# A change to a kernel

A Trainium2 kernel in raw Bass. Each change is traced through the code before it is run; then its result is given, and at the end why.

## The inputs

From the reference program:

~~~python
kernel_name = 'mk_gnn_preln_d2_gnn_r8_c65a3f'
~~~

The reference program's inputs, by name, type and shape:

~~~text
x: float32 [12500, 128]
src: int32 [212500]
dst: int32 [212500]
edge_attr_128: float32 [212500, 128]
L0_gnn_W: float32 [128, 128]
L0_gnn_a: float32 [4, 64]
L1_gnn_W_weight: float32 [384, 128]
L1_gnn_b_weight: float32 [128]
L1_gnn_W_gate: float32 [384, 128]
L1_gnn_b_gate: float32 [128]
~~~

## The kernel

This version passes the check below. Parts that the changes do not touch are left out, as marked.

~~~python
from contextlib import ExitStack
import concourse.bass as bass
from concourse import mybir
P = 128
F = 128
HEADS, HD = 4, 32
J = 8
GE = J * P
U = 4
V = 8
C = 4
PN = 128
# ... lines 13 to 16 left out
B = 32
# ... lines 18 to 20 left out
FAR = -8.0
H = P // 2
# ... lines 23 to 26 left out
AX = mybir.AxisListType
# ... lines 28 to 30 left out
def gnn_kernel(nc, x, src, dst, edge_attr, W, a, W_weight, b_weight, W_gate, b_gate, out):
    N, E = x.shape[0], src.shape[0]
    G = -(-E // (GE * U)) * U
    PAD = N + P
    PAD_SRC = -(-N // P) * P
    FULL, REST = E // GE, E % GE
# ... lines 37 to 41 left out
    GU, GV = G // U, G // V
    GC = G + U
# ... lines 44 to 49 left out
    with ExitStack() as ctx:
        def sb(name, shape, dt=F32):
            return ctx.enter_context(nc.sbuf_tensor(name, shape, dt))
        def sem(name):
            return ctx.enter_context(nc.semaphore(name))
        def sems(name, n):
            return [sem(f"{name}{i}") for i in range(n)]
# ... lines 57 to 60 left out
        x1 = dram("x1", [N + P, F])
# ... lines 62 to 64 left out
        table_a = dram("table_a", [N + P, 2 * F])
        table_b = dram("table_b", [N + P, 2 * F])
        parts = dram("parts", [(G + 1) * GE, YW])
        iota_n = sb("iota_n", [P, P])
        iota_p = sb("iota_p", [P, 1])
        iota_b = sb("iota_b", [P, 2, B, J], BF16)
        iota_m = sb("iota_m", [P, 4, B])
        place = sb("place", [P, KH])
        dump = sb("dump", [P, J])
# ... lines 74 to 80 stand in the diff
        zeros = sb("zeros", [P, 2 * F])
        masks = sb("masks", [P, B], I32)
        middle = sb("middle", [P, 1])
        eps = sb("eps", [P, 1])
        less_three = sb("less_three", [P, 1])
        tail = sb("tail", [P, 4, YW])
        w0 = sb("w0", [P, F])
        a_diag = sb("a_diag", [P, 2 * HEADS])
        w0t = sb("w0t", [P, TW + HEADS])
# ... lines 90 to 92 left out
        bias = sb("bias", [P, 2 * F])
# ... lines 94 to 97 left out
        pos = sb("pos", [P, GC, J])
        ends = sb("ends", [P, 4])
        base = sb("base", [P, G + 1])
# ... lines 101 to 105 left out
        win_i = sb("win_i", [P, G + 1], I32)
# ... lines 107 to 112 left out
        start_src = sb("start_src", [P, KH])
        win_src = sb("win_src", [P, KH])
        win_src_i = sb("win_src_i", [P, KH], I32)
# ... lines 116 to 126 stand in the diff
        std = sb("std", [P, XU, C])
        rstd = sb("rstd", [P, XU, C])
# ... lines 129 to 132 left out
        sd0 = sb("sd0", [P, XU, C, 3, HEADS], BF16)
        sd_rest = sb("sd_rest", [P, XU, C, HEADS])
# ... lines 135 to 147 left out
        lin = sb("lin", [P, J, HEADS])
        dst_score = sb("dst_score", [P, J, HEADS])
        to_edge = sb("to_edge", [P, 2, GE])
        to_node = sb("to_node", [P, 2, GE])
        msg = sb("msg", [P, 2, GE])
        x1w = sb("x1w", [P, F])
# ... lines 154 to 164 stand in the diff
        to_edge_b = to_edge[:, 0, :].bitcast(BF16)[:, 0:GE]
        ab = rows[:].rearrange("p s j f -> p s (j f)")[:, :, 0:2 * C * 2 * F].rearrange(
            "p s (h c f) -> p s h c f", h=2, c=C)
        flat_gat = gat[:].rearrange("p s f -> p (s f)")
        eat = flat_gat[:, 0:4 * 4 * P].rearrange("p (r h n) -> p r h n", r=2, h=2)
# ... lines 170 to 175 stand in the diff
        table_of = [h % 4 for h in range(2 * V)]
        near = hot[:, :, 0:J * H].rearrange("p s (a n u) -> p s a n u", a=2, n=H)
        iota_h = hot[:, 0, J * H:J * H + J // 2 * H].rearrange("p (n u) -> p n u", n=H)
        back = hot[:, 1, J * H:J * H + U * J].rearrange("p (s j) -> p s j", s=U)
        ids = t0[:].rearrange("p s c f -> p (s c f)")[:, 0:2 * GE].bitcast(I32).rearrange("p (c e) -> p c e", c=2)
        rel_rows = tail[:].rearrange("p c f -> p (c f)")[:, 0:GE].bitcast(BF16).rearrange("p (c e) -> p c e", c=2)
        def prep_int(k):
            return rows[:, k].rearrange("p j f -> p (j f)")[:, 0:2 * GE].bitcast(I32).rearrange(
# ... lines 184 to 192 left out
        consts, weights, w_ps, w_sb = sem("consts"), sem("weights"), sem("w_ps"), sem("w_sb")
        edges_in = sem("edges_in")
        prep_dve, prep_diag, prep_ps = sem("prep_dve"), sem("prep_diag"), sem("prep_ps")
        real_up, turned, idx_up = sem("real_up"), sem("turned"), sem("idx_up")
# ... lines 197 to 199 left out
        windows_known = sem("windows_known")
        tails = sem("tails")
        x_in = sems("x_in", XU)
        x_copied, t_stored = sem("x_copied"), sems("t_stored", XU)
        node_dve, node_var, node_std, node_xn = sem("node_dve"), sem("node_var"), sem("node_std"), sem("node_xn")
        node_rstd, node_scales, node_xd = sem("node_rstd"), sem("node_scales"), sem("node_xd")
        node_tp, node_ht, node_ps, half_up = sem("node_tp"), sem("node_ht"), sem("node_ps"), sem("half_up")
        node_out, scores_dve, scores_up = sem("node_out"), sem("scores_dve"), sem("scores_up")
        a_first, a_second, b_first, b_second = sem("a_first"), sem("a_second"), sem("b_first"), sem("b_second")
        nodes_done = sem("nodes_done")
        past_waits = sem("past_waits")
        pass_dve = sems("pass_dve", 3)
        pass_go, pass_done = sems("pass_go", 3), sems("pass_done", 3)
        rel_up, ids_in = sems("rel_up", 2), sem("ids_in")
        spread_up, to_edge_up = sems("spread_up", 2), sems("to_edge_up", 2)
        slot_up, msgs0, expanded = sem("slot_up"), sem("msgs0"), sem("expanded")
        gathered, sdw_in = sems("gathered", V), sems("sdw_in", U)
        dve0, to_node0 = sem("dve0"), sem("to_node0")
        acc_up, copied0 = sem("acc_up"), sem("copied0")
        x1_in, x1_st = sem("x1_in"), sem("x1_st")
# ... lines 220 to 227 stand in the diff
        placed = sems("placed", U)
        all_placed = sem("all_placed")
        rows_in, aw_in = sems("rows_in", U), sems("aw_in", U)
        back_up, near_up, to_node2, to_edge_ps, to_edge2 = sem("back_up"), sem("near_up"), sem("to_node2"), sem("to_edge_ps"), sem("to_edge2")
        z2_up, pre_up, acts, m_up = sem("z2_up"), sem("pre_up"), sem("acts"), sem("m_up")
        sum_up, copied2 = sem("sum_up"), sem("copied2")
        zeroed, added, sums_added = sem("zeroed"), sems("added", 4), sem("sums_added")
        both_in, out_st, both_added = sems("both_in", 6), sems("out_st", 6), sem("both_added")
        late_added = sem("late_added")
# ... lines 237 to 251 left out
        def sums_c(k):
            at = (to_node, to_edge, msg, xt, t0, hot)[k % 6]
            at = at[:].rearrange({3: "p a b -> p (a b)", 4: "p a b c -> p (a b c)"}[len(at.shape)])
            return (at.bitcast(F32) if k % 6 == 5 else at)[:, 0:LC]
        def sums_d(k):
            at = (srcf, dstf, src_i, pos, key, xn)[k % 6]
            at = at[:].rearrange({3: "p a b -> p (a b)", 4: "p a b c -> p (a b c)"}[len(at.shape)])
# ... lines 259 to 265 left out
        def _(sp):
# ... lines 267 to 377 left out
            with sp.Fori(0, passes2) as w:
                sp.wait_ge(pass_go[2], w + 1)
                sp.sem_inc(past_waits, 1)
                with sp.Fori(0, GU) as i:
                    for s in range(U):
                        sp.wait_ge(pre_up, 2 * (U * (w * GU + i) + s + 1))
                        load_rows(U * i + s, s)
                        for side in range(2):
                            first = sp.value_load(win_src_i[0:1, bass.ds(2 * (U * i + s) + side, 1)], min_val=0, max_val=N)
# ... lines 387 to 403 left out
        def _(pool):
            step = [0]
            def const(ins):
                step[0] += 1
                ins.then_inc(consts, 1)
                pool.wait_ge(consts, step[0])
# ... lines 410 to 425 left out
            const(nc.gpsimd.iota(dump_k[:], [[P, J]], base=G * GE - MIDDLE, channel_multiplier=1,
                                 allow_small_or_imprecise_dtypes=True))
            const(nc.gpsimd.iota(iota_m[:], [[0, 4], [1, B]], base=0, channel_multiplier=0,
                                 allow_small_or_imprecise_dtypes=True))
            const(nc.gpsimd.iota(iota_u, [[0, B], [1, J]], base=0, channel_multiplier=0,
                                 allow_small_or_imprecise_dtypes=True))
            const(nc.gpsimd.affine_select(out=ident[:], in_=ones[:], pattern=[[-1, P]], compare_op=ALU.is_equal,
                                          fill=0.0, base=0, channel_multiplier=1))
            const(nc.gpsimd.affine_select(out=before_3[:], in_=ones[0:B, :].rearrange("p (r n) -> p r n", r=4),
# ... lines 435 to 442 stand in the diff
            const(nc.gpsimd.memset(zeros[:], 0.0))
            for at, n, mask, less in ((0, B, LOW - 1, LOW // 2), (B, B, 0x3FFFF - (LOW - 1), MIDDLE), (2 * B, 2 * B, 0, 0)):
                const(nc.gpsimd.memset(masks[at:at + n, :], mask))
                const(nc.gpsimd.memset(middle[at:at + n, :], float(less)))
            const(nc.gpsimd.memset(tail[:], 0.0))
            const(nc.gpsimd.memset(tail[:, :, 2 * F:2 * F + 1], float(PAD_SRC)))
            const(nc.gpsimd.memset(dstf[:, G:GC, :], float(PAD)))
# ... lines 450 to 455 left out
            for s in range(XU):
                at = N + P // XU * s
                for table, empty, done in ((score_dst, zeros[:].bitcast(BF16)[0:P // XU, 0:3 * HEADS], t_stored),
                                           (table_b, zeros[0:P // XU, :], t_stored)):
                    pool.dma_start(table[at:at + P // XU, :], empty).then_inc(done[s], 16)
            pool.dma_start(table_a[N:N + P, :], zeros[:]).then_inc(tails, 16)
            pool.dma_start(x1[N:N + P, :], zeros[:, 0:F]).then_inc(tails, 16)
# ... lines 463 to 465 left out
            for k in range(4):
                at = E + k * per
# ... lines 468 to 538 left out
            with pool.Fori(0, passes2) as w:
                pool.wait_ge(pass_go[2], w + 1)
                pool.sem_inc(past_waits, 1)
                with pool.Fori(0, GV) as i:
                    turn = pool.snap(w * GV + i)
                    for s in range(V):
                        q = V * turn + s
                        first = [pool.value_load(win_src_i[0:1, bass.ds(2 * (V * i + s) + a, 1)], min_val=0, max_val=N)
# ... lines 547 to 559 left out
        def _(pe):
# ... lines 561 to 566 left out
            for k, (g0, n) in enumerate(CH):
                for s in range(2):
                    pe.wait_ge(real_up, 2 * k + s + 1)
                    for j in range(J):
                        mmi = pe.transpose(ps[:, 4 * k + 2 * s + j // 4, (j % 4) * P:(j % 4) * P + n],
# ... lines 572 to 574 left out
            def node_turned(layer, t, s):
# ... lines 576 to 580 left out
                for c in range(C):
                    mmi = pe.transpose(tp[:, c * PN:(c + 1) * PN], xn[0:PN, s, c, :], ident[0:PN, 0:PN])
                mmi.then_inc(node_tp, 1)
            def node_products(layer, t, s):
# ... lines 585 to 589 left out
                for c in range(C):
# ... lines 591 to 593 left out
                    mmi = pe.matmul(ps[0:PN, c, 0:width], ht[:, s % 2, c * PN:(c + 1) * PN], wt[:, 0:width],
                                    start=True, stop=True)
                    if layer == 1 and c % 2 == 1:
                        mmi.then_inc(half_up, 1)
                if layer == 0:
                    mmi.then_inc(node_ps, 1)
            def limits():
                pe.wait_ge(prep_diag, 1)
                for c in range(4):
                    mmi = pe.matmul(ps[:, 4 + c // 2, (c % 2) * P:(c % 2) * P + P], ones[:], diag[:, c, :],
                                    start=True, stop=True)
                mmi.then_inc(prep_ps, 1)
            def nodes(layer):
# ... lines 607 to 612 left out
                with pe.Fori(0, T // XU - (1 - layer)) as i:
                    for s in range(XU):
                        t = XU * (i + 1 - layer) + s
# ... lines 616 to 627 stand in the diff
            pe.matmul(ps[:, 0, :], zero_b[:, 0:P], zero_b[:, 0:2 * 2 * F], start=True, stop=False)
            with pe.Fori(0, GU) as i:
                for s in range(U):
                    pe.wait_ge(hist_hot, U * i + s + 1)
                    for h in range(2):
                        mmi = pe.matmul(ps[:, 0, 2 * F * h:2 * F * (h + 1)],
                                        hot_r[:, s, 0, B // 2 * h:B // 2 * (h + 1), :].rearrange("p b u -> p (b u)"),
                                        hot_r[:, s, 2].rearrange("p b u -> p (b u)"), start=False, stop=False,
                                        skip_group_check=True)
                    mmi.then_inc(hist_ps, 1)
            pe.matmul(ps[:, 0, :], zero_b[:, 0:P], zero_b[:, 0:2 * 2 * F], start=False, stop=True).then_inc(hist_ps, 1)
            pe.wait_ge(hist_up, 1)
            for h in range(2):
                mmi = pe.matmul(ps[:, 1, 0:B], same[:, h, :], hist[:, h, :], start=(h == 0), stop=(h == 1))
            mmi.then_inc(total_ps, 1)
            pe.wait_ge(first_up, 1)
            pe.matmul(ps[:, 0, 0:1], before_3[:].rearrange("p r n -> p (r n)"), total[0:B, 1, B - 1:B], start=True,
                      stop=True).then_inc(first_ps, 1)
            pe.wait_ge(counted_up, 1)
# ... lines 647 to 659 stand in the diff
                    twice = hot_j[:, s, j].rearrange("p r b -> p (r b)")
                    pe.transpose(turned_b[:, j, :], twice, ident_b[:]).then_inc(turned_ps, 1)
                    mmi = pe.matmul(ps[:, 7, j * B:J * B], twice,
                                    hot_j[:, s, j, 2, :].unsqueeze(1).to_broadcast([P, J - j, B]),
                                    start=(j == 0), stop=(j == J - 1), skip_group_check=True)
                mmi.then_inc(counts_ps, 1)
            def sum_messages(s, q):
# ... lines 667 to 707 stand in the diff
                    turn = pe.snap(w * GU + i + 1)
                    for s in range(U):
                        by_dst_step(s, U * turn + s, i + 1, turn, w, False)
                q = w * G + G
# ... lines 712 to 724 stand in the diff
            def turn_edges(s, q, turn):
                pe.wait_ge(ea_in[s], 32 * (turn + 1))
                for h in range(2):
                    pe.wait_ge(ea_t, 2 * q + h + 1)
                    for j in range(4 * h, 4 * h + 4):
                        mmi = pe.transpose(ps[:, 2 + h, (j % 4) * P:(j % 4 + 1) * P],
                                           ea[:, s, j * F:(j + 1) * F], ident[:])
# ... lines 732 to 738 stand in the diff
                    pe.wait_ge(part_up, 4 * q + k + 1)
                    for j in range(2 * k, 2 * k + 2):
# ... lines 741 to 743 left out
                        mmi = pe.matmul(z, to_edge[:, s % 2, j * P:(j + 1) * P], nodes_w[:, s, :],
                                        start=False, stop=True)
                    mmi.then_inc(z1_up, 1)
# ... lines 747 to 753 stand in the diff
                    for s in range(U):
                        q = U * turn + s
                        turn_edges((s + 1) % U, q + 1, turn if s < U - 1 else turn + 1)
                        edge_products(s, q, q + w, i, turn)
                turn = pe.snap(w * GU + GU - 1)
# ... lines 759 to 764 left out
            def turn_over(s, q):
                pe.wait_ge(to_node2, q + 1)
                for u in range(J // 2):
                    mmi = pe.transpose(turned_near(s)[:, u * P:(u + 1) * P],
                                       near[:, s, :, :, u].rearrange("p a n -> p (a n)"), ident_b[:])
                mmi.then_inc(to_edge_ps, 1)
            def add_sources(s, q, turn):
                pe.wait_ge(to_edge2, q + 1)
                pe.wait_ge(aw_in[s], 32 * (turn + 1))
                for u in range(J // 2):
                    if u % 2 == 0:
                        pe.wait_ge(pre_up, 2 * (U - 1) + 2 * q + u // 2 + 1)
                    for a in range(2):
                        mmi = pe.matmul(ps[:, 4 + u // 2 * 2 + a, (u % 2) * 2 * F:(u % 2 + 1) * 2 * F],
# ... lines 779 to 782 left out
            def sum_rows(s, q):
# ... lines 784 to 786 left out
                for u in range(J // 2):
                    for a in range(2):
                        at = (u // 2 * 4 + 2 * a + u % 2) * F
                        mmi = pe.matmul(ps[a * H:(a + 1) * H, 2 + a, 0:F], by_src[:, s, u, a, :],
# ... lines 791 to 809 left out
        def _(act):
# ... lines 811 to 822 left out
            act.sem_inc(copied0, 2)
            act.sem_inc(node_xn, XU)
            act.sem_inc(copied2, 2)
            act.sem_inc(x1_st, 16)
            act.sem_inc(node_out, 1)
# ... lines 828 to 833 stand in the diff
                    for s, to in enumerate((srcf, dstf)):
                        act.wait_ge(turned, 2 * k + s + 1)
                        for h in range(2):
                            nc.scalar.activation(
                                to[:, g0:g0 + n, 4 * h:4 * h + 4].rearrange("p g j -> p j g"),
                                ps[:, 4 * k + 2 * s + h, :].rearrange("p (j g) -> p j g", j=4)[:, :, 0:n],
                                ACT.Copy).then_inc(idx_up, 1)
            def root(n, s):
                act.wait_ge(node_var, n + 1)
                nc.scalar.activation(std[0:PN, s, :], mv[0:PN, s, :, 1], ACT.Sqrt,
                                     bias=eps[0:PN, :]).then_inc(node_std, 1)
            def normalise(n, s):
                act.wait_ge(node_scales, n + 1)
                for c in range(C // 2, C):
                    ins = nc.scalar.activation(xn[0:PN, s, c, :], xt[0:PN, s, c, :], ACT.Identity,
                                               scale=rstd[0:PN, s, c:c + 1], bias=shifts[0:PN, s, c:c + 1])
                ins.then_inc(node_xn, 1)
            def turned_out(layer, t, s):
                act.wait_ge(node_tp, t + layer * T + 1)
                nc.scalar.activation(ht[:, s % 2], tp[:, 0:NT], ACT.Relu).then_inc(node_ht, 1)
# ... lines 854 to 867 left out
            def nodes(layer):
# ... lines 869 to 882 left out
                with act.Fori(0, T // XU - 1) as i:
# ... lines 884 to 888 left out
            nodes(0)
            act.wait_ge(x_copied, 16 * LAST)
# ... lines 891 to 918 stand in the diff
            def evict_turned(s, q):
                for h in range(2):
                    act.wait_ge(ea_tp, 2 * q + h + 1)
                    nc.scalar.activation(eat[:, s % 2, h, :], ps[:, 2 + h, :], ACT.Copy).then_inc(ea_t, 1)
            def evict_rows(s, q, turn):
                act.wait_ge(placed[s], 16 * J * turn + 32)
                for k in range(4):
                    act.wait_ge(z1_up, 4 * U + 4 * q + k + 1)
                    nc.scalar.activation(rows[:, s, 2 * k:2 * k + 2, 0:2 * F],
                                         ps[:, 4 + k, :].rearrange("p (j f) -> p j f", j=2),
                                         ACT.Copy).then_inc(part_up, 1)
# ... lines 930 to 959 left out
            def count_back(s, g, round):
                act.wait_ge(rows_in[s], 16 * round + 16)
                for a in range(2):
                    ins = nc.scalar.activation(back[:, s, 4 * a:4 * a + 4],
# ... lines 964 to 1000 left out
            act.sem_inc(past_waits, 1)
# ... lines 1002 to 1007 left out
        @block.vector
        def _(dve):
# ... lines 1010 to 1015 stand in the diff
            dve.sem_inc(z2_up, 8)
            dve.sem_inc(m_up, 2)
# ... lines 1018 to 1024 left out
            def link(ins):
                step[0] += 1
                ins.then_inc(prep_dve, 1)
# ... lines 1028 to 1030 left out
            nc.vector.tensor_copy(w0t[:, F:TW + HEADS], ps[:, 1, 0:2 * HEADS]).then_inc(w_sb, 1)
            nc.vector.tensor_copy(bias[:], ps[:, 2, 0:2 * F]).then_inc(w_sb, 1)
# ... lines 1033 to 1068 left out
            def take_stats(layer, t, i, s):
                n = t + layer * T
                dve.wait_ge(x_in[s], 16 * (i + slot_rounds(s, layer) + 1))
                for c in range(C):
                    ins = nc.vector.bn_stats(stats[0:PN, s, c, :], xt[0:PN, s, c, :])
# ... lines 1074 to 1076 left out
                for c in range(C):
                    ins = nc.vector.bn_aggr(mv[0:PN, s, c, :], stats[0:PN, s, c, :])
# ... lines 1079 to 1139 left out
            def windows(phase, w, done):
                to, to_i, at, step = (win_src, win_src_i, start_src, H) if phase == 2 else (win, win_i, start, P)
                ops = 3 if phase == 2 else 7
                dve.wait_ge(pass_done[phase], done)
                nc.vector.tensor_scalar(to[:], at[:], float(N), None, ALU.min).then_inc(pass_dve[phase], 1)
                if phase < 2:
                    nc.vector.tensor_scalar(win_row[:], start_row[:], float(N), None, ALU.min).then_inc(
                        pass_dve[phase], 1)
                dve.wait_ge(pass_dve[phase], ops * w + (1 if phase == 2 else 2))
                nc.vector.tensor_copy(to_i[:], to[:]).then_inc(pass_dve[phase], 1)
                nc.vector.tensor_scalar(at[:], at[:], float(step), None, ALU.add).then_inc(pass_dve[phase], 1)
                if phase < 2:
                    nc.vector.tensor_scalar(start_row[:], start_row[:], float(step), None, ALU.add).then_inc(
                        pass_dve[phase], 1)
                    for c in range(2):
                        nc.vector.tensor_scalar(
                            rel_rows[:, c, :].rearrange("g (j p) -> g j p", j=J),
                            ids[:, c, :].rearrange("g (p j) -> g j p", j=J), win_row[:, c:c + 1], None,
                            ALU.subtract).then_inc(pass_dve[phase], 1)
                dve.wait_ge(pass_dve[phase], ops * w + ops)
                dve.sem_inc(pass_go[phase], 1)
            def relative(phase, of_edges, g, s):
                nc.vector.tensor_scalar(rel[:, s % U, :], of_edges, win[:, bass.ds(g, 1)], None, ALU.subtract).then_inc(
                    rel_up[phase], 1)
# ... lines 1164 to 1169 stand in the diff
                                               rel[:, s % U, :].unsqueeze(2).to_broadcast([P, J, P]), ALU.is_equal)
            def dst_of(g):
                return dstf[:, bass.ds(g, 1), :].rearrange("p g j -> p (g j)")
            def next_gather(s, g):
                nc.vector.tensor_copy(sidx[:, s, :], src_i[:, bass.ds(g, 1), :].rearrange(
# ... lines 1175 to 1212 left out
            at, d = 1, 1
            while d < B:
                link(nc.vector.tensor_copy(total[:, 3 - at, 0:d], total[:, at, 0:d]))
                link(nc.vector.tensor_tensor(total[:, 3 - at, d:B], total[:, at, d:B], total[:, at, 0:B - d], ALU.add))
                at, d = 3 - at, 2 * d
# ... lines 1218 to 1225 left out
            for r in range(4):
                ins = nc.vector.tensor_copy(ends_of[r * B:(r + 1) * B, :],
# ... lines 1228 to 1244 left out
            passes = dve.value_load(passes_i[0:1, 0, 2:3], min_val=1, max_val=WINDOWS)
            passes2 = dve.value_load(passes_i[0:1, 1, 2:3], min_val=1, max_val=2 * WINDOWS)
            link(nc.vector.tensor_copy(start[:], base[:]))
            dve.wait_ge(ids_in, 48)
            for c in range(2):
                link(nc.vector.tensor_reduce(base_row[:, c:c + 1], ids[:, c, :], AX.X, ALU.min))
            link(nc.vector.tensor_copy(start_row[:], base_row[:]))
# ... lines 1252 to 1261 stand in the diff
                nc.vector.tensor_tensor(run[:, 1:J + 1, :], ps[:, 7, 0:J * B].rearrange("p (j b) -> p j b", j=J),
                                        run[:, 0:1, :].to_broadcast([P, J, B]), ALU.add).then_inc(run_dve, 1)
                dve.wait_ge(run_dve, 3 * q + w + 2)
# ... lines 1265 to 1278 stand in the diff
                dve.wait_ge(dve0, 3 * q + 2)
                nc.vector.scalar_tensor_tensor(att, lin[:], SLOPE, lin[:], ALU.mult, ALU.max).then_inc(dve0, 1)
                dve.wait_ge(dve0, 3 * q + 3)
                nc.vector.tensor_tensor(
                    msg[:, s % 2, :].rearrange("p (j h d) -> p j h d", j=J, h=HEADS),
                    row[:, :, 0:F].rearrange("p j (h d) -> p j h d", h=HEADS),
                    att.unsqueeze(3).to_broadcast([P, J, HEADS, HD]), ALU.mult).then_inc(msgs0, 1)
# ... lines 1286 to 1315 stand in the diff
                windows(0, w, 2 * w + 1)
                nc.vector.tensor_copy(run[:, 0, :], run0[:]).then_inc(run_dve, 1)
                relative(0, dst_of(0), 0, 0)
                for v in range(V):
                    by_dst_step(v, w * G + v, v, w * GV, w, True)
                with dve.Fori(0, GV - 1) as i:
                    turn = dve.snap(w * GV + i + 1)
# ... lines 1323 to 1339 stand in the diff
            with dve.Fori(0, passes) as w:
                windows(1, w, w + 1)
                relative(1, dst_of(0), 0, 0)
                dve.wait_ge(spread_up[1], w * G + w + 1)
                by_node(to_edge[:, 0, :]).then_inc(to_edge_up[1], 1)
                dve.wait_ge(nodes_done, 2)
                with dve.Fori(0, GU) as i:
                    turn = dve.snap(w * GU + i)
                    for s in range(U):
# ... lines 1349 to 1351 left out
                        at = rel[:, s, :]
                        dve.wait_ge(rel_up[1], f + 1)
                        nc.vector.tensor_scalar(above[:], at, 0.0, None, ALU.is_ge).then_inc(dve1, 1)
                        dve.wait_ge(to_edge_up[1], f + 1)
                        nc.vector.tensor_tensor(shift[:], pos[:, bass.ds(g, 1), :].rearrange("p g j -> p (g j)"),
                                                dump_k[:], ALU.subtract).then_inc(dve1, 1)
# ... lines 1358 to 1436 left out
~~~

## The check

Each version is built for the chip and then run in the instruction-level simulator with its race detector on. The run must end, and the outputs must be finite and agree with the reference within bounds. A version can fail by a data race, a semaphore race, a deadlock, NaN or inf, wrong values, a read of memory that it has not written, or a refusal by the build. The simulator fills memory that was never written with NaN and refuses most reads of bytes that still belong to an earlier tile.

## Change 1, to the kernel above

~~~diff
--- before.py
+++ after.py
@@ -74,7 +74,7 @@
         dump_k = sb("dump_k", [P, J])
         ident = sb("ident", [P, P])
         ident_b = sb("ident_b", [P, P], BF16)
-        before_b = sb("before_b", [P, 4, P], BF16)
+        before_b = sb("before_b", [P, 3, P + B], BF16)
         before_3 = sb("before_3", [B, 4, B])
         ones = sb("ones", [P, P])
         ones_b = sb("ones_b", [P, B], BF16)
@@ -116,11 +116,9 @@
         run0 = sb("run0", [P, B], I32)
         run = sb("run", [P, J + 1, B], I32)
         run_parts = sb("run_parts", [P, J, B], I32)
-        digits = sb("digits", [P, 2, J, B], BF16)
         hot = sb("hot", [P, U, 4 * B * J], BF16)
-        hot_t = sb("hot_t", [P, 2, J, P], BF16)
-        earlier = sb("earlier", [P, J, P], BF16)
-        picked = sb("picked", [P, J, B])
+        hot_t = sb("hot_t", [P, 2, J, P + B], BF16)
+        picked = sb("picked", [P, 2, J, B + 1])
         xt = sb("xt", [P, XU, C, F])
         stats = sb("stats", [P, XU, C, 6])
         mv = sb("mv", [P, XU, C, 2])
@@ -154,11 +152,13 @@
         x1o = sb("x1o", [P, F])
         ps = ctx.enter_context(nc.psum_tensor("ps", [P, 8, 512], F32))
         spread = ps[:, 0:2, :]
-        iota_ps = ps[:, 5, 0:P]
-        iota_m_ps = ps[:, 5, P + J * HEADS:P + J * HEADS + 2 * B]
-        att = ps[:, 5, P:P + J * HEADS].rearrange("p (j h) -> p j h", j=J)
+        PLACES = (0, 3, 6, J)
+        sums_ps = ps[:, 1, 0:F]
+        scores_ps = ps[:, 1, F:F + J * 3 * HEADS]
+        iota_ps = ps[:, 6, 0:P]
+        iota_m_ps = ps[:, 6, P:P + 2 * B]
+        att = ps[:, 6, 2 * P:2 * P + J * HEADS].rearrange("p (j h) -> p j h", j=J)
         tp = ps[:, 6, :]
-        SCORES = F + J * B
         turned_b = ps[:, 2, :].bitcast(BF16).rearrange("p (j e) -> p j e", j=J)
         hot_r = hot[:].rearrange("p t (r b j) -> p t r b j", r=4, b=B)
         hot_j = hot[:].rearrange("p t (j r b) -> p t j r b", j=J, r=4)
@@ -170,6 +170,9 @@
         pre = flat_gat[:, 0:2 * J * 2 * F].rearrange("p (r j f) -> p r j f", r=2, j=J)
         sig = ea[:, 0:2, :].rearrange("p r (j f) -> p r j f", j=J)
         by_src = to_node[:].rearrange("p r n -> p (r n)").rearrange("p (s u a n) -> p s u a n", s=U, u=J // 2, a=2)
+        def match(b):
+            return ps[:, 3 + b, 0:(PLACES[b + 1] - PLACES[b]) * (P + B)].rearrange("p (j c) -> p j c", c=P + B)
+        earlier = xt[:].rearrange("p s c f -> p (s c f)").bitcast(BF16)[:, 0:2 * J * P].rearrange("p (r j n) -> p r j n", r=2, j=J)
         def fetched(v):
             return gat[:, v, :] if v < U else rows[:, v - U].rearrange("p j f -> p (j f)")[:, 0:J * TW]
         sums = [xn[:, k % XU, k // XU, :] for k in range(V)]
@@ -220,8 +223,7 @@
         hot_up, turned_ps, turned_sb = sem("hot_up"), sem("turned_ps"), sem("turned_sb")
         counts_ps = sem("counts_ps")
         run_dve, digits_up = sem("run_dve"), sem("digits_up")
-        equal_ps, earlier_up, places_ps, picked_up, pos_up = (
-            sem("equal_ps"), sem("earlier_up"), sem("places_ps"), sem("picked_up"), sem("pos_up"))
+        equal_ps, earlier_up, picked_up, pos_up = sem("equal_ps"), sem("earlier_up"), sem("picked_up"), sem("pos_up")
         ea_in, bw_in = sems("ea_in", U), sems("bw_in", U)
         ea_tp, ea_t, z1_up, part_up = sem("ea_tp"), sem("ea_t"), sem("z1_up"), sem("part_up")
         dve1, sidx_up = sem("dve1"), sem("sidx_up")
@@ -435,8 +437,8 @@
                                           pattern=[[0, 4], [1, B]], compare_op=ALU.is_gt, fill=0.0, base=0,
                                           channel_multiplier=-1))
             const(nc.gpsimd.memset(before_b[:], 0.0))
-            const(nc.gpsimd.affine_select(out=before_b[:], in_=before_b[:], pattern=[[0, 4], [1, P]],
-                                          compare_op=ALU.is_gt, fill=FAR, base=0, channel_multiplier=-1))
+            const(nc.gpsimd.affine_select(out=before_b[:, :, 0:P], in_=before_b[:, :, 0:P], pattern=[[0, 3], [-1, P]],
+                                          compare_op=ALU.is_gt, fill=FAR, base=0, channel_multiplier=1))
             for d in range(2):
                 const(nc.gpsimd.tensor_copy(iota_b[:, d], iota_n[:, 0:B].unsqueeze(2).to_broadcast([P, B, J])))
             const(nc.gpsimd.tensor_copy(ident_b[:], ident[:]))
@@ -616,12 +618,13 @@
                         node_turned(layer, t + 1, (s + 1) % XU)
                         node_products(layer, t, s)
                 node_products(layer, T - 1, 0)
-            def spread_rel(phase, i, s):
+            def spread_half(i, s, h, bank):
                 pick_row = ident_b[:, bass.ds(U // 2 * i + s // 2, 1)].to_broadcast([P, P])
-                for h in range(2):
-                    mmi = pe.matmul(spread[:, h, :], pick_row, rel_rows[:, s % 2, h * GE // 2:(h + 1) * GE // 2],
-                                    start=True, stop=True)
-                mmi.then_inc(spread_up[phase], 1)
+                return pe.matmul(spread[:, bank, :], pick_row, rel_rows[:, s % 2, h * GE // 2:(h + 1) * GE // 2],
+                                 start=True, stop=True)
+            def spread_rel(i, s):
+                spread_half(i, s, 0, 0)
+                spread_half(i, s, 1, 1).then_inc(spread_up[1], 1)
             nodes(0)
             pe.wait_ge(node_out, T + 1)
             zero_b = zeros[:].bitcast(BF16)
@@ -647,13 +650,6 @@
             pe.matmul(ps[:, 2, 0:KH], ones[:], counted[:, 1, :], start=True, stop=True).then_inc(counted_ps, 1)
             pe.wait_ge(windows_known, 2)
             passes = pe.value_load(passes_i[0:1, 0, 2:3], min_val=1, max_val=WINDOWS)
-            def find_places(s, q):
-                pe.wait_ge(earlier_up, 2 * q + 2)
-                for j in range(J):
-                    at = ps[:, 4, F + j * B:F + (j + 1) * B]
-                    pe.matmul(at, hot_t[:, s % 2, j, :], digits[:, s % 2, j, :], start=True, stop=False)
-                    mmi = pe.matmul(at, earlier[:, j, :], ones_b[:], start=False, stop=True)
-                mmi.then_inc(places_ps, 1)
             def turn_keys(s, q):
                 pe.wait_ge(hot_up, q + 1)
                 for j in range(J):
@@ -667,41 +663,43 @@
                 pe.wait_ge(to_node0, q + 1)
                 pe.wait_ge(copied0, q + 2)
                 pe.wait_ge(msgs0, q + 1)
-                out_ps = ps[:, 4, 0:F]
                 for j in range(J):
-                    mmi = pe.matmul(out_ps, to_node[:, s % 2, j * P:(j + 1) * P],
+                    mmi = pe.matmul(sums_ps, to_node[:, s % 2, j * P:(j + 1) * P],
                                     msg[:, s % 2, j * F:(j + 1) * F], start=(j == 0), stop=(j == J - 1))
                 mmi.then_inc(acc_up, 1)
             def match_keys(s, q):
                 pe.wait_ge(turned_sb, 2 * q + 2)
-                for h in range(2):
-                    pe.matmul(ps[:, 3 + 3 * h, :], ident_b[:], before_b[:].rearrange("p t n -> p (t n)"),
-                              start=True, stop=False, skip_group_check=True)
-                    for j in range(4 * h, 4 * h + 4):
-                        mmi = pe.matmul(ps[:, 3 + 3 * h, (j % 4) * P:(j % 4 + 1) * P], hot_t[:, s % 2, j, :],
-                                        hot_t[:, s % 2, j, :], start=False, stop=(j % 4 == 3), skip_group_check=True)
+                pe.wait_ge(earlier_up, 3 * q + 3)
+                pe.wait_ge(picked_up, 2 * q + 2)
+                for b in range(3):
+                    of = range(PLACES[b], PLACES[b + 1])
+                    pe.matmul(match(b), ident_b[:], before_b[:, 0:len(of), :], start=True, stop=False,
+                              skip_group_check=True)
+                    for j in of:
+                        mmi = pe.matmul(match(b)[:, j - of[0], :], hot_t[:, s % 2, j, 0:P], hot_t[:, s % 2, j, :],
+                                        start=False, stop=(j == of[-1]), skip_group_check=True)
                     mmi.then_inc(equal_ps, 1)
             def by_dst_step(s, q, i, turn, w, first):
                 if s > 0 or not first:
                     pe.wait_ge(digits_up, q)
                     turn_keys((s - 1) % U, q - 1)
+                pe.wait_ge(to_edge_up[0], 2 * q + 1)
+                spread_half(i, s, 1, 0).then_inc(spread_up[0], 1)
+                if s > 0 or not first:
                     sum_messages((s - 1) % U, q - 1)
-                    if s > 1 or not first:
-                        pe.wait_ge(picked_up, q)
-                        find_places((s - 2) % U, q - 2)
-                pe.wait_ge(to_edge_up[0], q + 1)
+                if s > 1 or not first:
+                    match_keys((s - 2) % U, q - 2)
+                pe.wait_ge(to_edge_up[0], 2 * q + 2)
                 pe.wait_ge(sdw_in[s], 16 * (turn + 1))
                 for j in range(J):
-                    mmi = pe.matmul(ps[:, 4, SCORES + j * 3 * HEADS:SCORES + (j + 1) * 3 * HEADS],
+                    mmi = pe.matmul(scores_ps[:, j * 3 * HEADS:(j + 1) * 3 * HEADS],
                                     to_edge_b[:, j * P:(j + 1) * P], sdw[:, s, :], start=True, stop=True)
                 mmi.then_inc(expanded, 1)
-                spread_rel(0, i, s + 1)
-                if s > 0 or not first:
-                    match_keys((s - 1) % U, q - 1)
+                spread_half(i, s + 1, 0, 0).then_inc(spread_up[0], 1)
             with pe.Fori(0, passes) as w:
                 pe.wait_ge(pass_go[0], w + 1)
                 pe.sem_inc(past_waits, 1)
-                spread_rel(0, 0, 0)
+                spread_half(0, 0, 0, 0).then_inc(spread_up[0], 1)
                 for s in range(U):
                     by_dst_step(s, w * G + s, 0, w * GU, w, True)
                 with pe.Fori(0, GU - 1) as i:
@@ -712,13 +710,10 @@
                 pe.wait_ge(digits_up, q)
                 turn_keys(U - 1, q - 1)
                 sum_messages(U - 1, q - 1)
-                pe.wait_ge(picked_up, q)
-                find_places(U - 2, q - 2)
+                match_keys(U - 2, q - 2)
+                pe.wait_ge(digits_up, q + 1)
                 match_keys(U - 1, q - 1)
-                pe.wait_ge(digits_up, q + 1)
-                pe.wait_ge(picked_up, q + 1)
                 pe.wait_ge(copied0, q + 2)
-                find_places(U - 1, q - 1)
             nodes(1)
             pe.wait_ge(a_second, 2 * T + 2)
             pe.wait_ge(b_second, 2 * T + 2)
@@ -732,7 +727,7 @@
                     mmi.then_inc(ea_tp, 1)
             def edge_products(s, q, f, i, turn):
                 pe.wait_ge(to_edge_up[1], f + 1)
-                spread_rel(1, i, s + 1)
+                spread_rel(i, s + 1)
                 pe.wait_ge(bw_in[s], 16 * (turn + 1))
                 pe.wait_ge(ea_t, 2 * q + 4)
                 for k in range(4):
@@ -747,7 +742,7 @@
             with pe.Fori(0, passes) as w:
                 pe.wait_ge(pass_go[1], w + 1)
                 pe.sem_inc(past_waits, 1)
-                spread_rel(1, 0, 0)
+                spread_rel(0, 0)
                 turn_edges(0, w * G, w * GU)
                 with pe.Fori(0, GU - 1) as i:
                     turn = pe.snap(w * GU + i)
@@ -828,6 +823,7 @@
             act.sem_inc(a_second, 2)
             act.sem_inc(ea_t, 2)
             act.sem_inc(part_up, 4)
+            act.sem_inc(earlier_up, 3)
             act.wait_ge(consts, N_CONST)
             def ids_out():
                 for k, (g0, n) in enumerate(CH):
@@ -891,28 +887,39 @@
             act.wait_ge(nodes_done, 1)
             act.wait_ge(windows_known, 2)
             passes = act.value_load(passes_i[0:1, 0, 2:3], min_val=1, max_val=WINDOWS)
+            def count_earlier(s, q):
+                for b in range(3):
+                    act.wait_ge(equal_ps, 3 * q + b + 1)
+                    if b == 0:
+                        act.wait_ge(pos_up, q + 1)
+                    for j in range(PLACES[b], PLACES[b + 1]):
+                        ins = nc.scalar.activation(earlier[:, s % 2, j], match(b)[:, j - PLACES[b], 0:P], ACT.Relu,
+                                                   bias=less_three[:], accum_out=picked[:, s % 2, j, B:B + 1])
+                    ins.then_inc(earlier_up, 1)
+            def by_dst_step(s, q, g, first):
+                act.sem_inc(past_waits, 1)
+                start_node = act.value_load(win_i[0:1, bass.ds(g, 1)], min_val=0, max_val=N)
+                for h in range(2):
+                    act.wait_ge(turned_ps, 8 * q + 8)
+                    nc.scalar.activation(hot_t[:, s % 2, 4 * h:4 * h + 4, 0:P], turned_b[:, 4 * h:4 * h + 4, :],
+                                         ACT.Copy).then_inc(turned_sb, 1)
+                act.wait_ge(x1_st, 16 * (q + 1))
+                act.sem_inc(past_waits, 1)
+                act.dma_start(x1w[:], x1[bass.ds(start_node, P), :]).then_inc(x1_in, 16)
+                if s > 0 or not first:
+                    count_earlier((s - 1) % U, q - 1)
+                act.wait_ge(copied0, q + 3)
+                act.dma_start(x1[bass.ds(start_node, P), :], x1o[:]).then_inc(x1_st, 16)
             with act.Fori(0, passes) as w:
                 act.wait_ge(pass_go[0], w + 1)
                 act.sem_inc(past_waits, 1)
-                with act.Fori(0, GU) as i:
-                    turn = act.snap(w * GU + i)
+                for s in range(U):
+                    by_dst_step(s, w * G + s, s, True)
+                with act.Fori(0, GU - 1) as i:
+                    turn = act.snap(w * GU + i + 1)
                     for s in range(U):
-                        q = U * turn + s
-                        act.sem_inc(past_waits, 1)
-                        first = act.value_load(win_i[0:1, bass.ds(U * i + s, 1)], min_val=0, max_val=N)
-                        for h in range(2):
-                            act.wait_ge(turned_ps, 8 * q + 8)
-                            nc.scalar.activation(hot_t[:, s % 2, 4 * h:4 * h + 4, :], turned_b[:, 4 * h:4 * h + 4, :],
-                                                 ACT.Copy).then_inc(turned_sb, 1)
-                        act.wait_ge(x1_st, 16 * (q + 1))
-                        act.sem_inc(past_waits, 1)
-                        act.dma_start(x1w[:], x1[bass.ds(first, P), :]).then_inc(x1_in, 16)
-                        for h in range(2):
-                            act.wait_ge(equal_ps, 2 * q + h + 1)
-                            nc.scalar.activation(earlier[:, 4 * h:4 * h + 4, :].rearrange("p j e -> p (j e)"),
-                                                 ps[:, 3 + 3 * h, :], ACT.Relu, bias=less_three[:]).then_inc(earlier_up, 1)
-                        act.wait_ge(copied0, q + 3)
-                        act.dma_start(x1[bass.ds(first, P), :], x1o[:]).then_inc(x1_st, 16)
+                        by_dst_step(s, U * turn + s, U * i + U + s, False)
+                count_earlier(U - 1, w * G + G - 1)
                 act.wait_ge(x1_st, 16 * (w * G + G + 1))
                 act.sem_inc(pass_done[0], 1)
             nodes(1)
@@ -1010,6 +1017,7 @@
             dve.sem_inc(expanded, U)
             dve.sem_inc(node_xd, XU)
             dve.sem_inc(picked_up, 2)
+            dve.sem_inc(pos_up, 2)
             dve.sem_inc(digits_up, 1)
             dve.sem_inc(z1_up, 4 * U)
             dve.sem_inc(pre_up, 2 * U)
@@ -1164,6 +1172,10 @@
             def by_node(to):
                 return nc.vector.tensor_scalar(to, spread.rearrange("p b n -> p (b n)"), iota_p[:],
                                                None, ALU.is_equal)
+            def half_by_node(q, w, h):
+                dve.wait_ge(spread_up[0], 2 * q + w + h + 1)
+                nc.vector.tensor_scalar(to_edge_b[:, h * GE // 2:(h + 1) * GE // 2], spread[:, 0, :], iota_p[:],
+                                        None, ALU.is_equal).then_inc(to_edge_up[0], 1)
             def by_edge(s, iota):
                 return nc.vector.tensor_tensor(to_node[:, s % 2, :].rearrange("p (j n) -> p j n", j=J),
                                                iota.unsqueeze(1).to_broadcast([P, J, P]),
@@ -1252,10 +1264,15 @@
             link(nc.vector.tensor_copy(iota_ps, iota_n[:]))
             link(nc.vector.tensor_copy(iota_m_ps, iota_m[:, 0:2].rearrange("p r n -> p (r n)")))
             def pick(s, q, g):
-                nc.vector.tensor_tensor(picked[:], ps[:, 4, F:F + J * B].rearrange("p (j b) -> p j b", j=J),
-                                        hot_j[:, s, :, 2, :], ALU.mult).then_inc(picked_up, 1)
-                dve.wait_ge(picked_up, q + 3)
-                nc.vector.tensor_reduce(pos[:, bass.ds(g, 1), :].rearrange("p g j -> p (g j)"), picked[:], AX.X,
+                dve.wait_ge(earlier_up, 3 * q + 6)
+                nc.vector.tensor_tensor(
+                    picked[:, s % 2, 0:6, 0:B].rearrange("p (b j) c -> p b j c", b=2),
+                    ps[:, 3:5, 0:3 * (P + B)].rearrange("p b (j c) -> p b j c", j=3)[:, :, :, P:P + B],
+                    hot_j[:, s, 0:6, 2, :].rearrange("p (b j) c -> p b j c", b=2), ALU.mult).then_inc(picked_up, 1)
+                nc.vector.tensor_tensor(picked[:, s % 2, 6:8, 0:B], match(2)[:, :, P:P + B], hot_j[:, s, 6:8, 2, :],
+                                        ALU.mult).then_inc(picked_up, 1)
+                dve.wait_ge(picked_up, 2 * q + 4)
+                nc.vector.tensor_reduce(pos[:, bass.ds(g, 1), :].rearrange("p g j -> p (g j)"), picked[:, s % 2], AX.X,
                                         ALU.add).then_inc(pos_up, 1)
             def split_run(s, q, w):
                 dve.wait_ge(run_dve, 3 * q + w + 1)
@@ -1265,14 +1282,14 @@
                 nc.vector.tensor_tensor(run_parts[:], run[:, 0:J, :], masks[:].unsqueeze(1).to_broadcast([P, J, B]),
                                         ALU.bitwise_and).then_inc(run_dve, 1)
                 dve.wait_ge(run_dve, 3 * q + w + 3)
-                nc.vector.tensor_scalar(digits[:, s % 2], run_parts[:], middle[:], None, ALU.subtract).then_inc(
+                nc.vector.tensor_scalar(hot_t[:, s % 2, :, P:P + B], run_parts[:], middle[:], None, ALU.subtract).then_inc(
                     digits_up, 1)
                 nc.vector.tensor_copy(run[:, 0, :], run[:, J, :]).then_inc(run_dve, 1)
             def messages(s, q, turn):
                 row = fetched(s).rearrange("p (j f) -> p j f", j=J)
                 dve.wait_ge(expanded, U + q + 1)
                 dve.wait_ge(gathered[s], 16 * J * (turn + 1))
-                nc.vector.tensor_reduce(dst_score[:], ps[:, 4, SCORES:SCORES + J * 3 * HEADS].rearrange(
+                nc.vector.tensor_reduce(dst_score[:], scores_ps.rearrange(
                     "p (j k h) -> p j h k", j=J, k=3), AX.X, ALU.add).then_inc(dve0, 1)
                 dve.wait_ge(dve0, 3 * q + 1)
                 nc.vector.tensor_tensor(lin[:], dst_score[:], row[:, :, F:TW], ALU.add).then_inc(dve0, 1)
@@ -1286,30 +1303,29 @@
             def add_sums(q):
                 dve.wait_ge(acc_up, q + 1)
                 dve.wait_ge(x1_in, 16 * (q + 1))
-                nc.vector.tensor_tensor(x1o[:], ps[:, 4, 0:F], x1w[:], ALU.add).then_inc(copied0, 1)
+                nc.vector.tensor_tensor(x1o[:], sums_ps, x1w[:], ALU.add).then_inc(copied0, 1)
             def by_dst_step(v, q, g, turn, w, first):
                 f = q + w
                 s = v % U
                 last = v > 0 or not first
+                if v > 2 or not first:
+                    pick((s - 3) % U, q - 3, g - 3)
                 if last:
                     messages((v - 1) % V, q - 1, turn if v > 0 else turn - 1)
                     dve.wait_ge(msgs0, q)
                     next_gather((v - 1) % V, g - 1 + V)
-                dve.wait_ge(spread_up[0], f + 1)
-                by_node(to_edge_b).then_inc(to_edge_up[0], 1)
+                half_by_node(q, w, 0)
                 relative(0, dst_of(g + 1), g + 1, s + 1)
                 if last:
                     dve.wait_ge(counts_ps, q)
                     split_run((s - 1) % U, q - 1, w)
+                half_by_node(q, w, 1)
                 one_hot(s, g).then_inc(hot_up, 1)
                 dve.wait_ge(rel_up[0], f + 1)
                 dve.wait_ge(copied0, q + 1)
                 by_edge(s, iota_ps).then_inc(to_node0, 1)
                 if last:
                     dve.wait_ge(expanded, U + q + 1)
-                if v > 1 or not first:
-                    dve.wait_ge(places_ps, q - 1)
-                    pick((s - 2) % U, q - 2, g - 2)
                 if last:
                     add_sums(q - 1)
             with dve.Fori(0, passes) as w:
@@ -1323,17 +1339,16 @@
                     for v in range(V):
                         by_dst_step(v, V * turn + v, V * i + V + v, turn, w, False)
                 q = w * G + G
+                pick(U - 3, q - 3, G - 3)
                 messages(V - 1, q - 1, w * GV + GV - 1)
                 dve.wait_ge(msgs0, q)
                 next_gather(V - 1, G - 1 + V)
                 dve.wait_ge(counts_ps, q)
                 split_run(U - 1, q - 1, w)
-                dve.wait_ge(places_ps, q - 1)
+                add_sums(q - 1)
                 pick(U - 2, q - 2, G - 2)
-                add_sums(q - 1)
-                dve.wait_ge(places_ps, q)
                 pick(U - 1, q - 1, G - 1)
-                dve.wait_ge(spread_up[0], (w + 1) * (G + 1))
+                dve.wait_ge(spread_up[0], (w + 1) * (2 * G + 1))
             nodes(1)
             link(nc.vector.tensor_copy(start[:], base[:]))
             link(nc.vector.tensor_copy(start_row[:], base_row[:]))
~~~

### Trace

1. Hunks in order.
- `before_b` becomes [P,3,160]. `digits` goes. `hot_t` becomes [P,2,J,160], `picked` [P,2,J,33], and `earlier` a bf16 view of `xt`.
- PSUM map: sums and scores go to bank 1, the iotas and `att` to bank 6, `match(b)` to banks 3, 4, 5. `turned_b` stays in bank 2, counts in bank 7, and the pass-0 spread uses bank 0.
- `places_ps` goes, and `before_b`'s triangle is mirrored.
- PE: `spread_half` is new and `find_places` is gone. `match_keys` now runs for q-2 instead of q-1, and the tail changes.
- ACT: `earlier_up` is primed with 3, `count_earlier` uses `accum_out`, and the loop is peeled.
- DVE: `pos_up` is primed with 2. `half_by_node` and a two-part `pick` three steps behind are new, `split_run` writes into `hot_t`, and the tail is reordered.

2. Shapes. `match(0)` and `match(1)` hold 3*160 = 480 fp32 columns and `match(2)` holds 320, each within one 512-column bank. Bank 1 uses 128+96 = 224 columns. In `pick`, `ps[:, 3:5, 0:480]` splits into b, j and c, with one PSUM input beside an SBUF one. The Trainium skill's Vector and PSUM pages allow that. All fit.

3. Does the mirrored triangle keep the rank? `match(b)[e, n]` now keeps 0 where e-n > 0 and FAR elsewhere. Relu with the bias, summed over n, gives edge e the number of earlier equal keys. The old form summed over partitions through `ones_b`. The columns P:P+B of `before_b` stay 0 from the memset, so the digit product is unchanged. The arithmetic agrees.

4. Spread handshake. `spread_up[0]` gains 1+2G per pass. At w=0, q=0 the waits are 1 and 2, and the last wait is (w+1)(2G+1). PE rewrites bank 0 only after `to_edge_up[0]` reaches 2q+1 or 2q+2, that is, after the DVE read of the previous half. For q=0 these are 1 and 2, for q=5 they are 11 and 12. Bank 0 closes.

5. Bank 1. `sum_messages(q-1)` waits `msgs0` q, so the score read of q-1 is over, and `copied0` q+1, so `add_sums(q-2)` is over. `add_sums(q-1)` waits `expanded` U+q+1, so the score matmuls of q have ended. The next write there waits for `copied0`. No two engines meet.

6. Banks 3 to 5. `match_keys(q)` waits `earlier_up` 3q+3, which with 3 primed is the count of q-1, and `picked_up` 2q+2, the products of q-1. ACT reads bank 3+b after `equal_ps` 3q+b+1. DVE reads after `earlier_up` 3q+6, so after all of ACT's reads. Ordered.

7. `picked` and the digits. ACT writes column B of slot q%2 after `pos_up` q+1, which is the reduce of q-2. `match_keys(q-2)` runs after `digits_up` q, which is one primed plus q-1 splits, covering q-2. In the tail `digits_up` q+1 covers the last. The digit rewrite by `split_run(q-1)` follows `counts_ps` q, incremented by PE after `match_keys(q-3)` in its order. The skill's TensorE page states that matmuls complete in program order. Closed.

8. Deadlock? At step q, DVE's `pick(q-3)` needs ACT step q-2, which needs PE's `match_keys(q-3)` in PE step q-1. That needs DVE's `pick(q-4)`, at the start of DVE step q-1. In the tail, `add_sums(q-1)` precedes the last two picks and ACT gets `copied0`. No cycle.

9. Bank 2, whose accesses did not change but whose neighbours did. PE writes it in `turn_keys(s, q)`: `pe.wait_ge(hot_up, q + 1)`, then `pe.transpose(turned_b[:, j, :], twice, ident_b[:])`. The body waits for nothing else. ACT reads it into `hot_t` after `turned_ps` 8q+8 and increments `turned_sb` twice. What holds the next transposes until ACT has read?

10. Before the change, PE step q ran `turn_keys(q-1)` and ended with `match_keys(q-1)`, whose `pe.wait_ge(turned_sb, 2 * q + 2)` proved ACT's copies of q-1 finished before `turn_keys(q)` in step q+1. After it, step q ends having called only `match_keys(q-2)`, so its `turned_sb` wait covers q-2.

11. First trips, w=0. PE step 1 runs `turn_keys(0)` and writes bank 2. There is no `match_keys` in that step, since s>1 is false. PE step 2 waits `digits_up` 2 and `hot_up` 2, then `turn_keys(1)` writes bank 2 again. Only later in step 2 does `match_keys(0)` wait `turned_sb` 2. ACT's two reads of turn 0 need only `turned_ps` 8. Nothing on PE before the second write shows they are done.

12. Could another chain order them? `digits_up` 2 means `split_run(0)`, which waits `counts_ps` 1, an increment by PE, not ACT. `hot_up` 2 is in DVE step 1, after `messages(0)`, both halves and `split_run(0)`. `add_sums(0)`, which waits `x1_in` 16 (the ACT DMA issued after copies 0), comes after `one_hot`, at the end of DVE step 1. PE's `copied0` wait in step 1 is 2, already primed. No edge leads from ACT's copies to the write. The printed call `one_hot(s, g)` carries no q; its body is left out.

13. Middle trip, q=6: `turn_keys(6)` in PE step 7 waits `digits_up` 7 and `hot_up` 7. Earlier waits reach `copied0` 7, which is `add_sums(4)` and so ACT's load of step 4; `turned_sb` 10, turn 4; and `earlier_up` for count 3. DVE step 6 before `one_hot` adds `earlier_up` for count 3 only. ACT's reads of turn 5 stay unordered with the writes of turn 6. In the tail, `turn_keys(U-1, q-1)` has the same gap. The skill's PSUM page says a TensorE write with a ScalarE read on one bank and quadrant together is a collision, and ACT could also copy the next keys.

14. `earlier` over `xt`: the last activations write `xt` before `pass_done[0]`, and the layer-1 load's wait is left out. This stays undecided and is met later in any case.

15. Forecast: values, counts and the other banks hold up. The moved `match_keys` took away the only wait guarding `turned_b`, so the race detector should meet a write in bank 2 unordered with ACT's read, from the second turn of keys on. This is a data race, ahead of any other candidate.

Verdict before the run: it fails with a data race (chance of passing: 8 in 100).

### Result

The version failed with a data race.

~~~text
PsumBankConflict: PSUM bank conflict (core 0): PE WRITE(ps) and the earlier Activation READ(ps) both use PSUM bank 2, partitions 0-31, and nothing orders them: the earlier instruction is Activation instruction #202 and engine PE is only synchronized with Activation instructions through #200.
Prior Instruction I-4493 : ACT Activation wait:S[turned_ps]>=R[Activation_tmp_4488] out=[dt.bfloat16@hot_t_set+640:[[2560, 128], [160, 4], [1, 128]]] in=[dt.bfloat16@ps_set+2560:[[8192, 128], [1, 512]], 0, 1, 0] func=ActivationFunctionType.Copy  update:S[turned_sb]++1
Current Instruction I-2660 :  PE Matmult wait:S[hot_up]>=R[PE_tmp_2633] out=[dt.bfloat16@ps_set+2048:[[8192, 128], [1, 128]]] in=[dt.bfloat16@ident_b_set:[[128, 128], [1, 128]], dt.bfloat16@hot_set+1024:[[4096, 128], [1, 128]]] start_tensor_calc=True stop_tensor_calc=True is_transpose=True tile_size=(128, 128) tile_position=(0, 0)  update:S[turned_ps]++1
~~~

## Trying a fix

Steps 9 to 13 found this. PE's transpose I-2660, held only by `hot_up`, writes bank 2 against ACT copy I-4493, `Activation instruction #202`; PE is synchronized only through #200. `turn_keys(s, q)` needs the previous turn's two copies: `turned_sb` at 2q, covering body and tail.

~~~diff
--- before.py
+++ after.py
@@ -653,4 +653,5 @@
             def turn_keys(s, q):
                 pe.wait_ge(hot_up, q + 1)
+                pe.wait_ge(turned_sb, 2 * q)
                 for j in range(J):
                     twice = hot_j[:, s, j].rearrange("p r b -> p (r b)")
~~~

Turn q adds two `turned_sb` increments, so 2q proves turns through q-1 are copied. ACT step q-1 needs transposes from PE step q and `copied0` q+1 from DVE step q-1, both before PE step q+1, so no cycle appears. What remains is a fault hidden behind this one, chiefly the `earlier` view of `xt` against the layer-1 loads, whose waits are left out. Passing is likelier than not. Chance of passing: 77 in 100.

The patched version failed with a data race.

~~~text
RaceCondition: Single-core race (core 0)
WRITE(xt) without proper synchronization with prior op WRITE(xt) which is Activation instruction #2689, but this WRITE is only synchronized with Activation instructions through #2687. The current op is SDMA packets on HWDGE queue of SP (qSPDynamicHW) engines 0,1,2,3,4,5,6,7,8,9,10,11,12,13,14,15 (#419 on engine 0).
Prior Instruction I-4933 : ACT Activation wait:S[pos_up]>=R[Activation_tmp_4930] out=[dt.bfloat16@xt_set+1024:[[4096, 128], [1, 128]], dt.float32@picked_set+296:[[528, 128], [1, 1]]] in=[dt.float32@ps_set+1536:[[4096, 128], [1, 128]], dt.float32@less_three_set:[[1, 128], [1, 1]], 1, 0] func=ActivationFunctionType.Relu 
[cut]
~~~

### A second try, on top of the first

The first fault is gone; another that it hid shows. SP's DMA (#419) writes `xt` synchronized with Activation only through #2687, while I-4933, #2689, wrote it; the rest is cut. Offsets 1024 in `xt_set` and 296 in `picked_set` mean slot 1, j=0 of `count_earlier`. The change's `earlier` view of `xt` set it off. The tail's `count_earlier(U - 1, ...)` follows the last `x1` store, so SP likely starts the layer-1 load on that store. SP's wait is left out, so this repair gives these never-read outputs a place that the layer-1 load does not write. `xn[:, :, 2:4]` supplies eight rows; `normalise` rewrites them after `node_scales`, hence after the last `pick`. One set suffices: `match_keys(q)` waits `earlier_up` 3q+3.

~~~diff
--- before.py
+++ after.py
@@ -173,5 +173,5 @@
         def match(b):
             return ps[:, 3 + b, 0:(PLACES[b + 1] - PLACES[b]) * (P + B)].rearrange("p (j c) -> p j c", c=P + B)
-        earlier = xt[:].rearrange("p s c f -> p (s c f)").bitcast(BF16)[:, 0:2 * J * P].rearrange("p (r j n) -> p r j n", r=2, j=J)
+        earlier = [xn[:, j % XU, C // 2 + j // XU, :] for j in range(J)]
         def fetched(v):
             return gat[:, v, :] if v < U else rows[:, v - U].rearrange("p j f -> p (j f)")[:, 0:J * TW]
@@ -895,5 +895,5 @@
                         act.wait_ge(pos_up, q + 1)
                     for j in range(PLACES[b], PLACES[b + 1]):
-                        ins = nc.scalar.activation(earlier[:, s % 2, j], match(b)[:, j - PLACES[b], 0:P], ACT.Relu,
+                        ins = nc.scalar.activation(earlier[j], match(b)[:, j - PLACES[b], 0:P], ACT.Relu,
                                                    bias=less_three[:], accum_out=picked[:, s % 2, j, B:B + 1])
                     ins.then_inc(earlier_up, 1)
~~~

No activation of `count_earlier` touches `xt` any more, so the SP load has nothing of it to meet. Eight disjoint rows keep one turn's writes apart, and `equal_ps` separates turns. PE's layer-0 reads of `xn` precede its `equal_ps` increments. The risk is a left-out use of those rows during pass 0; the printed `sums` takes only rows 0 and 1 of each slot. No space is added, so passing is likelier than not. Chance of passing: 76 in 100.

The patched version passed the check.

The pass confirms both patches together; no run tested the `xn` rows without the `turned_sb` wait, and the patched version was not run on a chip. It cures both faults and gives up only the two-set bf16 layout of `earlier`. SP's layer-1 wait and other uses of `xn` were guessed from left-out lines. The transpose was not "held only by `hot_up`": `by_dst_step` also waits for `digits_up`.

## Why change 1 failed

Two engines on one PSUM bank and quadrant must be ordered. The rule comes from the first message and the Trainium skill's PSUM page, which gives `PSUM_COLLISION` and wrong read data on trn2, so a chip run whose timing overlaps is harmed (not run). Before the change, the wait inside `match_keys(q-1)`, called before the next transposes, protected bank 2.

The second fault has its own rule: a buffer lent to another phase must have its last accesses completed, and not merely issued, before that phase's DMA refills it. Before the change `earlier` was a tensor of its own, which no DMA loaded. With `earlier` laid over `xt`, the tail's writes are followed on ACT only by the wait for `x1_st` and by the plain `act.sem_inc(pass_done[0], 1)`, and neither proves those activations complete. Their own `earlier_up` increments do, and DVE's picks wait for those, but the second message shows that SP's load was not ordered after them; the lines with SP's wait are left out.

The trace in hindsight. The forecast was right, by the real cause of the first failure. Steps 9 to 11 decided it and hold, and step 11 named the turns in the first message.

Recounted for step 13: `turned_sb` 10 covers turn 4, `copied0` 7 is `add_sums(4)`, `earlier_up` 15 is the count of turn 3.

Step 12 rested partly on the left-out body of `one_hot`. The first message settles that doubt, since it reports no ordering that covers ACT's read.

Step 14 raised `earlier` over `xt` as a doubt and left it undecided. The second run settles it: this was a second fault, met later, as the step said it would be, and hidden by the first. The step's premise, that the last activations write `xt` before `pass_done[0]`, holds only in program order, because the plain increment does not wait for them to complete. The patched version takes `earlier` out of `xt` and so no longer depends on that order.

To carry over. When a software pipeline is deepened by moving a consumer call one step later, list the waits inside that call and check which shared buffer or PSUM bank each one also released. A single-buffered bank such as `turned_b` then needs its own wait before the next write, unless another chain of waits already orders that write after the reads. When a scratch tensor becomes a view of another phase's buffer, check also that its last reads and writes have completed before that phase's first load.
